# A change to a kernel

A Trainium2 kernel in raw Bass. Each change is traced through the code before it is run; then its result is given, and at the end why.

## The inputs

From the reference program:

~~~python
kernel_name = 'mk_xattn_ffn_d4_seqx_r8_39cdc7'
~~~

The reference program's inputs, by name, type and shape:

~~~text
x: float32 [8, 256, 128]
ctx_2048: float32 [8, 256, 256]
mask_BxS2_if0: int32 [8, 256]
mask_BxS2_fk1: float32 [8, 256]
L0_xattn_Wq: float32 [128, 1024]
L0_xattn_Wkv: float32 [256, 2048]
L0_xattn_null_kv: float32 [2, 64]
L0_xattn_Wout: float32 [1024, 128]
L0_xattn_ln_scale: float32 [128]
L0_xattn_ln_bias: float32 [128]
L0_ffn_W_r: float32 [128, 128]
L0_ffn_W_k: float32 [128, 128]
L0_ffn_W_v: float32 [128, 128]
L0_ffn_mu_r: float32 [128]
L0_ffn_mu_k: float32 [128]
L1_xattn_W_in: float32 [128, 128]
L1_xattn_b_in: float32 [128]
L1_xattn_g_res: float32 [128]
L1_xattn_g_init: float32 [256]
L1_ffn_weight: float32 [128, 128]
L1_ffn_aux_weight1: float32 [128, 128]
L1_ffn_aux_weight2: float32 [128, 128]
L1_ffn_bias: float32 [128]
L2_xattn_w_qkv: float32 [384, 128]
L2_xattn_w_proj: float32 [128, 128]
L2_xattn_b_proj: float32 [128]
L2_ffn_router_w: float32 [8, 128]
L2_ffn_w1_w: float32 [8, 512, 128]
L2_ffn_w1_b: float32 [8, 512]
L2_ffn_w2_w: float32 [8, 128, 512]
L2_ffn_w2_b: float32 [8, 128]
L2_ffn_wg_w: float32 [8, 512, 128]
L2_ffn_wg_b: float32 [8, 512]
L3_xattn_W_src: float32 [256, 256]
L3_xattn_b_src: float32 [256]
L3_xattn_W_tgt: float32 [128, 128]
L3_xattn_b_tgt: float32 [128]
L3_xattn_W_out: float32 [128, 256]
L3_xattn_b_out: float32 [128]
L3_ffn_router_w: float32 [128, 8]
L3_ffn_router_b: float32 [8]
L3_ffn_sw1: float32 [128, 256]
L3_ffn_sb1: float32 [256]
L3_ffn_sw2: float32 [256, 128]
L3_ffn_sb2: float32 [128]
L3_ffn_rw1: float32 [8, 128, 256]
L3_ffn_rb1: float32 [8, 256]
L3_ffn_rw2: float32 [8, 256, 128]
L3_ffn_rb2: float32 [8, 128]
~~~

## The kernel

This version passes the check below. Parts that the changes do not touch are left out, as marked.

~~~python
from contextlib import ExitStack
import numpy as np
import concourse.bass as bass
from concourse import mybir
F32 = mybir.dt.float32
F32R = mybir.dt.float32r
BF16 = mybir.dt.bfloat16
I32 = mybir.dt.int32
ALU = mybir.AluOpType
ACT = mybir.ActivationFunctionType
AX = mybir.AxisListType
P = 128
B, T, D = 8, 256, 128
CTX = 256
PAIRS = B // 2
TT = T // P
NT = 2 * TT
N = 2 * T
EPS = 1e-5
EPS_OUT = 1e-6
GH = 4
RING = 3
H0, D0 = 16, 64
H2, D2 = 16, 8
H3, D3 = 8, 16
NE = 8
F2 = 512
FT2 = F2 // P
F3 = 256
FT3 = F3 // P
E3 = NE + 1
NEG = -1.0e30
SLOT2, SLOT3 = 32, 64
MASKROW = 48
MROW = P - 1
class Attn:
    def __init__(self, name, groups_of_batch, halves, scale, srow):
        self.name, self.gpb, self.halves, self.scale, self.srow = name, groups_of_batch, halves, scale, srow
        self.groups = 2 * groups_of_batch
        self.items = GH * halves
        self.keys = 2 * P * halves
A0 = Attn("L0", H0 // GH, 1, float(D0) ** -0.5, D0)
A2 = Attn("L2", H2 // GH, 2, float(D2) ** -0.5, MROW)
A3 = Attn("L3", H3 // GH, 1, float(D3) ** -0.5, MROW)
def order(a):
    for q in range(2):
        yield "project", 0, q
        yield "take", 0, q
    for q in range(2):
        yield "split", 0, q
    yield "before", 0, 0
    yield from (("scores", 0, c) for c in range(GH))
    yield "project", 1, 0
    yield "take", 1, 0
    yield "turn", 0, 0
    yield "project", 1, 1
    yield "take", 1, 1
    for q in range(2):
        yield "split", 1, q
    late = []
    for u in range(a.groups):
        near, far = u + 1 < a.groups, u + 2 < a.groups
        for k in range(4):
            if near and k < 2:
                yield "scores", u + 1, 2 * k
            if far and k == 3:
                yield "project", u + 2, 1
            if near and k == 2:
                yield "turn", u + 1, 0
            for n in range(k * a.items // 4, (k + 1) * a.items // 4):
                yield "exp", u, n
                if n == k * a.items // 4:
                    if near and k < 2:
                        yield "scores", u + 1, 2 * k + 1
                    if far and k == 2:
                        yield "take", u + 2, 0
                if late and (late[0][0] != "values" or n % GH == 1):
                    yield late.pop(0)
                    if late and late[0][0] == "tail" and late[0][2] == 0:
                        yield late.pop(0)
                if n % GH == GH - 1:
                    late.append(("values", u, n // GH))
                    if n == a.items - 1 and u % a.gpb == a.gpb - 1:
                        late += [("tail", u // a.gpb, phase) for phase in range(3)]
            if far and k == 1:
                yield "project", u + 2, 0
            if far and k == 2:
                yield "split", u + 2, 0
            if far and k == 3:
                yield "take", u + 2, 1
                yield "split", u + 2, 1
    yield from late
EARLY = [("wq0", H0 * D0), ("ident", P), ("wk0", 2 * H0 * D0), ("wv0", 2 * H0 * D0),
         ("tri", 2 * T), ("decay", 2 * T), ("iota", T), ("srow", 2), ("nkcol", 1), ("esum", 4 * 32),
         ("nullv", H0 // 2 * P), ("wout0", H0 // 2 * D), ("sel0", H0 // 2 * P), ("wcT", D),
         ("a1", D), ("a2", D)]
LATE = [("wr", D), ("wk", D), ("wv", D), ("mu", 2), ("win", D), ("gres", 1),
        ("wq2", 4 * P), ("wk2", 4 * P), ("perm2", 4 * P), ("wv2", D), ("wp2", 2 * D), ("rt2", NE),
        ("bg2", NE * FT2), ("b12", NE * FT2), ("gb", 9), ("b2e", D), ("etri", NE * NE),
        ("wq3", 4 * P), ("wk3", 2 * 4 * P), ("bq3", 4), ("bk3", 4), ("msel", 4), ("wv3", 2 * D),
        ("wox3", D), ("wo3", 2 * D), ("rt3", NE), ("fw1", E3 * F3), ("fb1", E3 * FT3),
        ("fw2", E3 * FT3 * D), ("fb2", D)]
ROWS = [("nk", D0), ("ls0", D), ("lb0", D), ("ginit", D), ("bin", D), ("bff1", D), ("bp2", D),
        ("bv3", D), ("bo3", D), ("rb3", NE), ("sb2", D)]
SCRATCH = ("tri", "nullv", "wcT", "a1", "a2")
def signals():
    s = {}
    s.update(w_early=0, w_late=0, rows=0, pl=0, pre_dve=0, pre_pe=0, pre_act=0, pre_pool=0)
# ... lines 109 to 112 left out
    s.update(p_ss=1, p_rp=1, p_hp=1, p_eq=1, p_bd=1, p_bds=1, p_pb=1, p_g=1, p_dep=1, p_deps=1,
             p_pd=1, p_pds=1)
    for a in (A0, A2, A3):
        g, n = a.groups, a.name
        s.update({f"{n}proj": 2 * g, f"{n}score": 8 * g, f"{n}max": 8 * g, f"{n}mt": g, f"{n}mte": g,
                  f"{n}mrow": 16 * g, f"{n}st": a.items * g, f"{n}p": a.items * g,
                  f"{n}pv": a.halves * g})
    s.update(L0act=2 * 2 * A0.groups, L0qkr=2 * A0.groups, L0v=8, L0ve=8, L0o=A0.groups, L0oe=A0.groups,
             L0nul=2, L0pn=2, L0rr=2, L0r=8, L0rm=8, L0y=2, L0ys=2, L0yr=2, L0yx=2, L0init=1, xlb=1)
    s.update(f_a=1, f_r=1, f_k=1, f_rp=1, f_kp=1, f_th=1, f_kr=1, f_ka=1, f_v=1)
# ... lines 123 to 125 left out
    s.update(L3tm=2 * A3.groups, L3bp=2 * A3.groups,
             L3k=2 * A3.groups, L3q=GH * A3.groups, L3v=1, L3vt=1, L3ve=1, L3mask=1, L3xb=1)
    for n in ("L2", "L3"):
        s.update({f"{n}oe": 2, f"{n}tn": 2, f"{n}on": 2, f"{n}tb": 2, f"{n}ont": 2, f"{n}y": 2,
                  f"{n}yx": 2})
# ... lines 131 to 135 left out
    s.update(w_in0=64, w_in1=64, sb2x=1)
    return s
def program(nc, t, steps):
    sig = signals()
    sig.update(dve=steps[0], pool=steps[1])
    made = {}
    with ExitStack() as ctx:
        def sb(name, shape, dt=F32, where=None):
            return (where or ctx).enter_context(nc.sbuf_tensor(name + "_sb", shape, dt))
        S = {n: ctx.enter_context(nc.semaphore(n + "_sem")) for n in sig}
# ... lines 146 to 193 left out
        def region():
            return ExitStack()
# ... lines 196 to 227 left out
        bank = [ctx.enter_context(nc.psum_tensor(f"bank{i}", [P, 512], F32)) for i in range(8)]
        SB_, TB, OB, PJ, PX = bank[0:2], bank[2:4], bank[4:6], bank[6], bank[7]
        def turn(eng, it):
            base = {}
            for k in sorted({sig[n] for n in sig if sig[n]}):
                base[k] = eng.alloc_register(f"base{k}")
                eng.reg_alu(base[k], it, k, ALU.mult)
            return base, eng.alloc_register("count")
        def count(eng, regs, name, n=None, cut=False):
            base, value = regs
            n = sig[name] if n is None else n
            assert 0 < n <= sig[name], (name, n)
            eng.reg_add(value, base[sig[name]], n)
            if cut:
                eng.wait_ge(S[name], 1)
            return value
        def four(ap):
            return ap.rearrange("p (n d) -> p n d", n=NT)
        block = ctx.enter_context(nc.Block())
        def stack_row(a, u):
            if a is A0:
                return qk0[D0:D0 + 1, u % RING, :, 0, 0:T], mT[:, :]
            q = q2 if a is A2 else q3
            return q[MROW:MROW + 1, u % RING, :, :].bitcast(F32), mTr[:, :].bitcast(F32)
        @block.sync
        def _(sp):
            def load_pair(i, first):
                sp.dma_start(xin[:, :, :], t["x"][i].rearrange("p (n d) -> p n d", n=NT)).then_inc(S["x_in"], 16)
                sp.dma_start(ctxT[:, :, :, :], t["ctxT"][i].rearrange("p (k b j) -> p k b j", k=2, b=2)).then_inc(S["ctx_in"], 16)
                sp.dma_start(ctxN[:, :, :], t["ctxN"][i].rearrange("p (n d) -> p n d", n=NT)).then_inc(S["ctx_in"], 16)
                sp.dma_start(maskB[:, :], t["maskrow"][i].broadcast_to([P, N])).then_inc(S["ctx_in"], 16)
                sp.dma_start(maskC[:, :], t["maskcol"][i]).then_inc(S["ctx_in"], 16)
# ... lines 260 to 269 left out
                def at_cut(name, n=None):
                    return count(sp, regs, name, n, cut=True)
                def rows_of_maxima(a):
                    for u in range(a.groups):
                        sp.wait_ge(S[a.name + "mte"], at_cut(a.name + "mte", u + 1))
                        dst, src = stack_row(a, u)
                        sp.dma_start(dst, src).then_inc(S[a.name + "mrow"], 16)
                def expert(e):
                    if e >= 2:
                        sp.wait_ge(S["g_y"], at_cut("g_y", FT2 * (e - 1)))
                    sp.dma_start(stream[:, e % 2, :, :], t["experts"][e].rearrange("p (k f) -> p k f", k=3))\
                      .then_inc(S[f"w_in{e % 2}"], 16)
# ... lines 282 to 298 left out
        def _(pe):
# ... lines 300 to 315 left out
            with pe.Fori(0, PAIRS) as it:
                regs = turn(pe, it)
                def at(name, n=None):
                    return count(pe, regs, name, n)
                def norm_transposes(part):
                    for n in range(NT):
                        pe.wait_ge(S["xn"], at("xn", NT * part + n + 1))
                        m = pe.transpose(PX[:, n * P:(n + 1) * P], xn[:, n, :], ident[:, :])
                    m.then_inc(S["tr"], 1)
# ... lines 325 to 341 left out
                def depool_2():
                    pe.wait_ge(S["p_bds"], at("p_bds"))
                    for b in range(2):
                        for q in range(TT):
                            m = mm(SB_[1][:, b * T:(b + 1) * T], bds[:, b * TT + q, :], trib[:, q, :],
                                   start=(b == q == 0), stop=(q == 1), skip_group_check=True)
                    m.then_inc(S["p_pb"], 1)
                def depool_3():
                    pe.wait_ge(S["p_g"], at("p_g"))
                    pe.wait_ge(S["p_deps"], at("p_deps"))
                    for b in range(2):
                        for q in range(TT):
                            for s in range(TT):
                                m = mm(TB[1][:, (b * TT + q) * P:(b * TT + q + 1) * P],
                                       gsel[:, s, b, q * P:(q + 1) * P], dep[:, b * TT + s, :],
                                       start=(b == q == s == 0), stop=(s == 1), skip_group_check=True)
                    m.then_inc(S["p_pd"], 1)
                def project0(u, q):
                    b, pair = u // A0.gpb, 2 * (u % A0.gpb) + q
                    cols = slice(pair * P, (pair + 1) * P)
                    n = 2 * u + q
                    if n:
                        pe.wait_ge(S["L0act"], at("L0act", 2 * n))
                        pe.wait_ge(S["L0qkr"], at("L0qkr", n))
                    mm(PJ[:, 0:T], w["wq0"][:, cols], xnT[:, b * T:(b + 1) * T], start=True, stop=True)
                    for k in range(2):
                        m = mm(PJ[:, T:2 * T], w["wk0"][:, k * H0 * D0:][:, cols], ctxT[:, k, b, :],
                               start=(k == 0), stop=(k == 1), skip_group_check=True)
                    m.then_inc(S["L0proj"], 1)
                def project2(u, q):
                    b, s = u // A2.gpb, u % A2.gpb
                    if 2 * u + q:
                        pe.wait_ge(S["L2k"], at("L2k", u)) if q == 0 else pe.wait_ge(S["L2q"], at("L2q", GH * (u + 1)))
                    sl = slice(s * P, (s + 1) * P)
                    if q == 0:
                        m = mm(PJ[:, 0:T], w["wq2"][:, sl], xnT[:, b * T:(b + 1) * T], start=True, stop=True)
                    else:
                        mm(PJ[:, 0:T], w["perm2"][:, sl], ctxT[:, 0, b, :], start=True, stop=True)
                        m = mm(PJ[:, T:2 * T], w["wk2"][:, sl], xnT[:, b * T:(b + 1) * T],
                               start=True, stop=True, skip_group_check=True)
                    m.then_inc(S["L2proj"], 1)
                def project3(u, q):
                    b, s = u // A3.gpb, 2 * (u % A3.gpb) + q
                    n = 2 * u + q
                    if n:
                        pe.wait_ge(S["L3tm"], at("L3tm", n))
                    mm(PJ[:, 0:T], w["wq3"][:, s * P:(s + 1) * P], xnT[:, b * T:(b + 1) * T], start=True, stop=True)
                    for k in range(2):
                        m = mm(PJ[:, T:2 * T], w["wk3"][:, (k * 4 + s) * P:(k * 4 + s + 1) * P], ctxT[:, k, b, :],
                               start=(k == 0), stop=(k == 1), skip_group_check=True)
                    m.then_inc(S["L3proj"], 1)
                def scores(a, u, c):
                    for i in range(TT):
                        n = 8 * u + TT * c + i
                        if n >= 2:
                            pe.wait_ge(S[a.name + "max"], at(a.name + "max", n - 1))
                        dst = SB_[n % 2]
                        if a is A0:
                            if i == 0 and c % 2 == 0:
                                pe.wait_ge(S["L0qkr"], at("L0qkr", 2 * u + c // 2 + 1))
                            rows = slice(D0 * (c % 2), D0 * (c % 2 + 1))
                            m = mm(dst[:, 0:T + 2], qkr0[rows, u % 2, c // 2, 0, i * P:(i + 1) * P],
                                   qkr0[rows, u % 2, c // 2, 1, :],
                                   start=True, stop=True)
                        elif a is A2:
                            if i == 0 and c == 0:
                                pe.wait_ge(S["L2q"], at("L2q", GH * (u + 1)))
                                pe.wait_ge(S["L2k"], at("L2k", u + 1))
                            m = mm(dst[:, :], q2[0:MROW, u % RING, c, i * P:(i + 1) * P], k2[0:MROW, u % RING, :],
                                   start=True, stop=True)
                        else:
                            if i == 0 and c % 2 == 0:
                                pe.wait_ge(S["L3q"], at("L3q", 2 * (2 * u + c // 2 + 1)))
                                pe.wait_ge(S["L3k"], at("L3k", 2 * u + c // 2 + 1))
                            m = mm(dst[:, 0:T], q3[0:MROW, u % RING, c, i * P:(i + 1) * P],
                                   k3[0:MROW, u % RING, c // 2, :], start=True, stop=True)
                        m.then_inc(S[a.name + "score"], 1)
                def turn_maxima(a, u):
                    pe.wait_ge(S[a.name + "max"], at(a.name + "max", 8 * (u + 1)))
                    if u:
                        pe.wait_ge(S[a.name + "mte"], at(a.name + "mte", u))
                    if a is A0 and u == a.gpb + 1:
                        pe.wait_ge(S["L0yx"], at("L0yx", 1))
                    for i in range(TT):
                        src = nmS[:, u // a.gpb, i, u % a.gpb:P:32] if a is A0 else nm[:, u % 2, i, :]
                        m = pe.transpose(PX[0:GH, i * P:(i + 1) * P], src, ident[:, :])
                    m.then_inc(S[a.name + "mt"], 1)
                def scores_T(a, u, h, c):
                    n = a.items * u + GH * h + c
                    if n >= 2:
                        pe.wait_ge(S[a.name + "p"], at(a.name + "p", n - 1))
                    if h == c == 0:
                        pe.wait_ge(S[a.name + "mrow"], at(a.name + "mrow", 16 * (u + 1)))
                    dst = TB[n % 2]
                    for j in range(2):
                        key = slice((2 * h + j) * P, (2 * h + j + 1) * P)
                        if a is A0:
                            k, q = qk0[0:D0 + 1, u % RING, c, 1, key], qk0[0:D0 + 1, u % RING, c, 0, 0:T]
                        elif a is A2:
                            k, q = k2[:, u % RING, key], q2[:, u % RING, c, :]
                        else:
                            k, q = k3[:, u % RING, c // 2, key], q3[:, u % RING, c, :]
                        m = mm(dst[:, j * T:(j + 1) * T], k, q, start=(j == 0), stop=(j == 1), skip_group_check=True)
                    m.then_inc(S[a.name + "st"], 1)
                def values(a, u, h):
                    pe.wait_ge(S[a.name + "p"], at(a.name + "p", a.items * u + GH * (h + 1)))
                    b, g = u // a.gpb, u % a.gpb
                    buf = (a.halves * u + h) % 2
                    if a is A0:
                        if u:
                            pe.wait_ge(S["L0oe"], at("L0oe", u))
# ... lines 453 to 460 left out
                        m.then_inc(S["L0o"], 1)
                        if b and g == 0:
                            pe.wait_ge(S["L0rm"], at("L0rm", 4))
                        for j in range(2):
                            for c in range(GH):
                                m = mm(OB[1][32 * c:32 * c + 32, 0:T], w["esum"][:, g * 32:(g + 1) * 32],
                                       pbuf[:, buf, c, j * T:(j + 1) * T],
                                       start=(g == j == 0), stop=(g == a.gpb - 1 and j == 1), skip_group_check=True)
                        m.then_inc(S["L0pv"], 1)
                        return
                    if b and g == h == 0:
                        pe.wait_ge(S[a.name + "oe"], at(a.name + "oe", 1))
                    vv = v2 if a is A2 else v3
                    of_set = H2 // (2 * GH) if a is A2 else 1
                    s, first = g // of_set, g % of_set == 0
                    for j in range(2):
                        for c in range(GH):
                            m = mm(OB[0][32 * c:32 * c + 32, s * T:(s + 1) * T], vv[:, b, 2 * h + j, GH * g + c, :],
                                   pbuf[:, buf, c, j * T:(j + 1) * T], start=(first and h == j == 0),
                                   stop=(g % of_set == of_set - 1 and h == a.halves - 1 and j == 1),
                                   skip_group_check=True)
                    m.then_inc(S[a.name + "pv"], 1)
                def finish0(b):
                    pe.wait_ge(S["L0mte"], at("L0mte", A0.gpb * (b + 1) if b else A0.gpb + 1))
                    mm(PX[:, 0:T], wn0[:, :], xnT[:, b * T:(b + 1) * T], start=True, stop=False, skip_group_check=True)
                    for i in range(TT):
                        m = mm(PX[:, i * P:(i + 1) * P], nmS[:, b, i, :], ident[:, :], start=False, stop=(i == 1),
                               skip_group_check=True)
                    m.then_inc(S["L0nul"], 1)
                    pe.wait_ge(S["L0rr"], at("L0rr", b + 1))
                    for q in range(4):
                        dst = PX if q % 2 == 0 else OB[1]
                        if q >= 2:
                            pe.wait_ge(S["L0rm"], at("L0rm", 4 * b + q - 1))
                        for k in range(2):
                            m = mm(dst[:, k * T:(k + 1) * T], w["sel0"][:, (2 * q + k) * P:(2 * q + k + 1) * P],
                                   rr[:, :], start=(k == 0), stop=(k == 1), skip_group_check=True)
                        m.then_inc(S["L0r"], 1)
                    pe.wait_ge(S["L0rm"], at("L0rm", 4 * b + 4))
                    for i in range(TT):
                        for q in range(H0 // 2):
                            mm(PX[:, i * P:(i + 1) * P], oT0[:, q, i * P:(i + 1) * P], w["wout0"][:, q * D:(q + 1) * D],
                               start=(i == q == 0), stop=False, skip_group_check=True)
                        m = mm(PX[:, i * P:(i + 1) * P], pn[:, i * P:(i + 1) * P], nvw[:, :], start=False, stop=True,
                               skip_group_check=True)
                    m.then_inc(S["L0y"], 1)
                def finish(a, b, phase):
                    n = a.name
                    if phase == 0:
                        pe.wait_ge(S[n + "oe"], at(n + "oe", b + 1))
                        if b:
# ... lines 512 to 516 left out
                        m.then_inc(S[n + "tn"], 1)
                    elif phase == 1:
                        pe.wait_ge(S[n + "on"], at(n + "on", b + 1))
                        for k in range(NT):
                            m = pe.transpose(OB[1][:, k * P:(k + 1) * P], on[:, k, :], ident[:, :])
                        m.then_inc(S[n + "tb"], 1)
                    else:
                        pe.wait_ge(S[n + "ont"], at(n + "ont", b + 1))
                        wo = w["wp2"] if a is A2 else w["wo3"]
                        for i in range(TT):
                            dst = OB[1][:, i * P:(i + 1) * P]
# ... lines 528 to 533 left out
                        m.then_inc(S[n + "y"], 1)
                def attention(a, project, before, tail):
                    for step, u, n in order(a):
                        if step == "project":
                            project(u, n)
                        elif step == "scores":
                            scores(a, u, n)
                        elif step == "before":
                            before()
                        elif step == "turn":
                            turn_maxima(a, u)
                        elif step == "exp":
                            scores_T(a, u, n // GH, n % GH)
                        elif step == "values":
                            values(a, u, n)
                        elif step == "tail":
                            tail(u, n)
                def values0():
                    n = 0
                    for b in range(2):
# ... lines 554 to 564 left out
                def values2():
                    for n in range(NT):
                        m = mm(TB[0][:, n * P:(n + 1) * P], xnT[:, n * P:(n + 1) * P], w["wv2"][:, :],
                               start=(n == 0), stop=True, skip_group_check=True)
                    m.then_inc(S["L2v"], 1)
                    pe.wait_ge(S["L2ve"], at("L2ve", 4))
                    pe.wait_ge(S["L2ext"], at("L2ext"))
                def values3():
                    for n in range(NT):
                        for k in range(2):
                            m = mm(TB[0][:, n * P:(n + 1) * P], ctxT[:, k, n // TT, (n % TT) * P:(n % TT + 1) * P],
                                   w["wv3"][:, k * D:(k + 1) * D], start=(n == k == 0), stop=(k == 1),
                                   skip_group_check=True)
                    m.then_inc(S["L3v"], 1)
                    pe.wait_ge(S["L3ve"], at("L3ve"))
                def tokens_by(lhs, wgt, dst, name):
                    for n in range(NT):
                        m = mm(dst[:, n * P:(n + 1) * P], lhs[:, n * P:(n + 1) * P], wgt, start=(n == 0), stop=True,
                               skip_group_check=True)
                    m.then_inc(S[name], 1)
                def route(part, n, rt_):
                    pe.wait_ge(S["xT"], at("xT", part + 1))
                    for k in range(NT):
                        m = mm(PJ[:, k * NE:(k + 1) * NE], xnT[:, k * P:(k + 1) * P], rt_[:, :], start=(k == 0),
                               stop=True, skip_group_check=True)
                    m.then_inc(S[n + "lg"], 1)
                def gate_bias(n, b2):
                    pe.wait_ge(S[n + "gate"], at(n + "gate"))
                    for k in range(NT):
                        m = pe.transpose(PX[0:NE, k * P:(k + 1) * P], gates[:, k, :], ident[:, :])
                    m.then_inc(S[n + "gt"], 1)
                    pe.wait_ge(S[n + "gts"], at(n + "gts"))
                    for k in range(NT):
                        m = mm(PJ[:, k * P:(k + 1) * P], gT[:, k * P:(k + 1) * P], b2, start=(k == 0), stop=True,
                               skip_group_check=True)
                    m.then_inc(S[n + "bias"], 1)
                depool_1()
                norm_transposes(0)
                depool_2()
                pe.wait_ge(S["xT"], at("xT", 1))
                pe.wait_ge(S["L0init"], at("L0init"))
                depool_3()
                pe.wait_ge(S["p_pds"], at("p_pds"))
                attention(A0, project0, values0, lambda b, phase: finish0(b) if phase == 0 else None)
                norm_transposes(1)
                pe.wait_ge(S["w_late"], 16 * len(LATE))
                pe.wait_ge(S["f_k"], at("f_k"))
                mm(TB[0][:, :], w["wk"][:, :], xk, start=True, stop=True).then_inc(S["f_kp"], 1)
                pe.wait_ge(S["f_r"], at("f_r"))
                tokens_by(xr, w["wr"][:, :], SB_[0], "f_rp")
                pe.wait_ge(S["f_ka"], at("f_ka"))
                tokens_by(ka, w["wv"][:, :], SB_[1], "f_v")
                norm_transposes(2)
                pe.wait_ge(S["xT"], at("xT", 3))
                pe.wait_ge(S["L1w"], at("L1w"))
                tokens_by(xnT, win[:, :], SB_[0], "L1y")
                norm_transposes(3)
                pe.wait_ge(S["xT"], at("xT", 4))
                tokens_by(xnT, wc[:, :], SB_[1], "L1fy")
                norm_transposes(4)
                pe.wait_ge(S["xT"], at("xT", 5))
                pe.wait_ge(S["L2init"], at("L2init"))
                attention(A2, project2, values2, lambda b, phase: finish(A2, b, phase))
                norm_transposes(5)
                route(5, "L2", w["rt2"])
                def expert_out2(n):
                    e, f = n // FT2, n % FT2
                    pe.wait_ge(S["g_h"], at("g_h", n + 1))
                    if f == 0 and e >= 2:
                        pe.wait_ge(S["g_ty"], at("g_ty", e - 1))
                    for k in range(NT):
                        m = mm(OB[e % 2][:, k * P:(k + 1) * P], hb[:, n % 3, k * P:(k + 1) * P],
                               stream[:, e % 2, 2, f * P:(f + 1) * P], start=(f == 0 and k == 0), stop=(f == FT2 - 1),
                               skip_group_check=True)
                    m.then_inc(S["g_y"], 1)
# ... lines 640 to 662 left out
                def expert_out3(n):
                    e, f = n // FT3, n % FT3
                    pe.wait_ge(S["h_h"], at("h_h", n + 1))
                    if f == 0 and e >= 2:
                        pe.wait_ge(S["h_ty"], at("h_ty", e - 1))
                    for k in range(NT):
                        m = mm(OB[e % 2][:, k * P:(k + 1) * P], hb[:, n % 3, k * P:(k + 1) * P],
                               w["fw2"][:, n * D:(n + 1) * D], start=(f == 0 and k == 0), stop=(f == FT3 - 1),
                               skip_group_check=True)
                    m.then_inc(S["h_y"], 1)
# ... lines 673 to 683 left out
        def _(act):
# ... lines 685 to 687 left out
            with act.Fori(0, PAIRS) as it:
                regs = turn(act, it)
                def at(name, n=None):
                    return count(act, regs, name, n)
                def norm_out(part):
                    act.wait_ge(S["tr"], at("tr", part + 1))
                    f(xnT[:, :], PX[:, :], ACT.Copy).then_inc(S["xT"], 1)
                def turned(a, u):
                    act.wait_ge(S[a.name + "mt"], at(a.name + "mt", u + 1))
                    if u:
                        act.wait_ge(S[a.name + "mrow"], at(a.name + "mrow", 16 * u))
                    f((mT if a is A0 else mTr)[:, :], PX[0:GH, 0:T], ACT.Copy).then_inc(S[a.name + "mte"], 1)
                def exps(a, u, n):
                    k = a.items * u + n
                    act.wait_ge(S[a.name + "st"], at(a.name + "st", k + 1))
                    j = a.halves * u + n // GH
                    if n % GH == 0 and j >= 2:
                        act.wait_ge(S[a.name + "pv"], at(a.name + "pv", j - 1))
                    f(pbuf[:, j % 2, n % GH, :], TB[k % 2][:, :], ACT.Exp, scale=a.scale).then_inc(S[a.name + "p"], 1)
                def take0(u, q):
                    n = 2 * u + q
                    act.wait_ge(S["L0proj"], at("L0proj", n + 1))
                    if u >= RING:
                        act.wait_ge(S["L0st"], at("L0st", A0.items * (u - RING + 1)))
                    for c in range(2):
                        f(qk0[0:D0, u % RING, 2 * q + c, :, 0:T],
                          PJ[64 * c:64 * c + 64, :].rearrange("p (k t) -> p k t", k=2), ACT.Copy)\
                            .then_inc(S["L0act"], 1)
                def take2(u, q):
                    gb = w["gb"]
                    n = 2 * u + q
                    act.wait_ge(S["L2proj"], at("L2proj", n + 1))
                    if n >= 2:
                        act.wait_ge(S["L2q"], at("L2q", GH * u)) if q == 0 else act.wait_ge(S["L2k"], at("L2k", u))
                    if q == 0:
                        f(bpart[0][:, 0:T], PJ[:, 0:T], ACT.Copy, scale=gb[:, 0:1]).then_inc(S["L2bp"], 1)
                    else:
                        f(bpart[1][:, :], PJ[:, :], ACT.Identity, scale=gb[:, 2:3], bias=gb[:, 8:9])\
                            .then_inc(S["L2bp"], 1)
                def take3(u, q):
                    gb = w["gb"]
                    n = 2 * u + q
                    masked = (tmp, tmp2)[n % 2]
                    act.wait_ge(S["L3tm"], at("L3tm", n + 1))
                    if n >= 2:
                        act.wait_ge(S["L3k"], at("L3k", n - 1))
                    f(bpart[n % 2][:, 0:T], masked[:, 0:T], ACT.Copy, scale=gb[:, 4:5])
                    f(bpart[n % 2][:, T:2 * T], masked[:, T:2 * T], ACT.Copy, scale=gb[:, 6:7])\
                        .then_inc(S["L3bp"], 1)
                def attention(a, take, before, tail):
                    for step, u, n in order(a):
                        if step == "take":
                            take(u, n)
                        elif step == "before":
                            before()
                        elif step == "turn":
                            turned(a, u)
                        elif step == "exp":
                            exps(a, u, n)
                        elif step == "tail":
                            tail(u, n)
                def v0_out():
                    for n in range(0, 8, 2):
                        act.wait_ge(S["L0v"], at("L0v", n + 1))
                        b, j, h = n // 4, n // 2 % 2, n % 2
                        if n:
                            act.wait_ge(S["L0ve"], at("L0ve", n))
                        f(v0[:, b, j, h * 512:(h + 1) * 512], TB[n % 2][:, :], ACT.Copy).then_inc(S["L0ve"], 1)
                def v2_out():
                    act.wait_ge(S["L2v"], at("L2v"))
                    for b in range(2):
                        for k in range(2):
                            dst = v2[:, b, 2:4, :, 9 * k:9 * k + D2].rearrange("p j (s k c) d -> p j s k c d", s=2, k=2)[:, :, :, k]
                            src = TB[0][:, b * T:(b + 1) * T].rearrange("p (j s k c d) -> p j s k c d", j=2, s=2, k=2, c=4)[:, :, :, k]
                            f(dst.rearrange("p j s c d -> p (j s) c d"), src.rearrange("p j s c d -> p (j s) c d"),
                              ACT.Copy).then_inc(S["L2ve"], 1)
                def tail0(b, phase):
                    if phase:
                        return
                    act.wait_ge(S["L0nul"], at("L0nul", b + 1))
                    if b:
                        act.wait_ge(S["L0y"], at("L0y", b))
                    f(pn[:, :], PX[:, 0:T], ACT.Exp, scale=A0.scale).then_inc(S["L0pn"], 1)
                def tail(a):
                    n = a.name
                    def run(b, phase):
                        if phase == 0:
                            act.wait_ge(S[n + "pv"], at(n + "pv", a.halves * a.gpb * (b + 1)))
                            f(oe, OB[0][:, :], ACT.Copy).then_inc(S[n + "oe"], 1)
                        if phase == 1:
                            act.wait_ge(S[n + "tb"], at(n + "tb", b + 1))
                            f(ont, four(OB[1][:, :]), ACT.Copy).then_inc(S[n + "ont"], 1)
                    return run
                act.wait_ge(S["ctx_in"], at("ctx_in"))
                for n, unused in enumerate((xnT[:, 0:CTX], xnT[:, CTX:2 * CTX], pn[:, :], rr[:, :])):
# ... lines 783 to 787 left out
                f(dep, four(TB[0][:, :]), ACT.Copy).then_inc(S["p_deps"], 1)
                attention(A0, take0, v0_out, tail0)
                norm_out(1)
                act.wait_ge(S["f_kp"], at("f_kp"))
# ... lines 792 to 798 left out
                norm_out(4)
                attention(A2, take2, v2_out, tail(A2))
                norm_out(5)
                def route(n):
                    act.wait_ge(S[n + "dl"], at(n + "dl"))
                    f(ex[:, :, :], lg[:, :, :], ACT.Exp).then_inc(S[n + "ex"], 1)
                def gates_out(n):
                    act.wait_ge(S[n + "gt"], at(n + "gt"))
                    f(gT[:, :], PX[0:NE, :], ACT.Copy).then_inc(S[n + "gts"], 1)
                route("L2")
                for n in range(NE * FT2):
                    act.wait_ge(S["g_zg"], at("g_zg", n + 1))
# ... lines 811 to 827 left out
        def _(dve):
# ... lines 829 to 859 left out
            with dve.Fori(0, PAIRS) as it:
                regs = turn(dve, it)
                def at_cut(name, n=None):
                    return count(dve, regs, name, n, cut=True)
                def at(name, n=None):
                    return count(dve, regs, name, n)
                def mark(ins):
                    made["dve"] += 1
                    ins.then_inc(S["dve"], 1)
                    return made["dve"]
                def after(k):
                    dve.wait_ge(S["dve"], at_cut("dve", k))
                def link(ins):
                    after(mark(ins))
                def norm(part, src):
                    for n in range(NT):
                        k = mark(v.bn_stats(st6[:, n, :], src[:, n, :]))
                    after(k)
                    for n in range(NT):
                        m = v.bn_aggr(mv[:, n, :], st6[:, n, :])
                    m.then_inc(S["mv"], 1)
                    dve.wait_ge(S["rs"], at("rs", part + 1))
                    for n in range(NT):
                        v.tensor_scalar(xn[:, n, :], src[:, n, :], mv[:, n, 0:1], rs[:, n:n + 1], ALU.subtract,
                                        ALU.mult).then_inc(S["xn"], 1)
                    dve.wait_ge(S["xn"], at_cut("xn", NT * (part + 1)))
# ... lines 886 to 899 left out
                def round0(u, q):
                    n = 2 * u + q
                    dve.wait_ge(S["L0act"], at("L0act", 2 * (n + 1)))
                    if n == 0:
                        dve.wait_ge(S["L0init"], at("L0init"))
                    if u >= 2:
                        dve.wait_ge(S["L0score"], at("L0score", 8 * (u - 1)))
                    v.tensor_copy(qkr0[:, u % 2, q, :, 0:T], PJ[:, :].rearrange("p (k t) -> p k t", k=2))\
                        .then_inc(S["L0qkr"], 1)
                def q_low(q_, c, rows, x_, scale, high, signal):
                    v.scalar_tensor_tensor(q_[rows, c, :], x_[rows, 0:T], scale[rows, :], high[rows, 0:T].bitcast(F32),
                                           ALU.mult, ALU.add).then_inc(S[signal], 1)
                def split2(u, q):
                    gb = w["gb"]
                    dve.wait_ge(S["L2bp"], at("L2bp", 2 * u + q + 1))
                    if u >= RING:
                        dve.wait_ge(S["L2st"], at("L2st", A2.items * (u - RING + 1)))
                    if q == 0:
                        for c in range(GH):
                            q_low(q2[:, u % RING], c, slice(SLOT2 * c, SLOT2 * (c + 1)), PJ, gb[:, 1:2], bpart[0], "L2q")
                    else:
                        v.scalar_tensor_tensor(k2[:, u % RING, :], PJ[:, :], gb[:, 3:4], bpart[1][:, :].bitcast(F32),
                                               ALU.mult, ALU.add).then_inc(S["L2k"], 1)
                def mask3(u, q):
                    b, n = u // A3.gpb, 2 * u + q
                    s = 2 * (u % A3.gpb) + q
                    masked = (tmp, tmp2)[n % 2]
                    dve.wait_ge(S["L3proj"], at("L3proj", n + 1))
                    if n >= 2:
                        dve.wait_ge(S["L3q"], at("L3q", 2 * n - 2))
                    v.scalar_tensor_tensor(masked[:, 0:T], PJ[:, 0:T], w["bq3"][:, s:s + 1], mqk[:, b, 0, :], ALU.add,
                                           ALU.mult)
                    v.scalar_tensor_tensor(masked[:, T:2 * T], PJ[:, T:2 * T], w["bk3"][:, s:s + 1], mqk[:, b, 1, :],
                                           ALU.add, ALU.mult).then_inc(S["L3tm"], 1)
                def split3(u, q):
# ... lines 935 to 938 left out
                    if u >= RING:
                        dve.wait_ge(S["L3st"], at("L3st", A3.items * (u - RING + 1)))
                    v.scalar_tensor_tensor(k3[:, u % RING, q, :], masked[:, T:2 * T], gb[:, 7:8],
                                           bpart[n % 2][:, T:2 * T].bitcast(F32), ALU.mult, ALU.add)\
                        .then_inc(S["L3k"], 1)
                    for c in range(2):
                        q_low(q3[:, u % RING], 2 * q + c, slice(SLOT3 * c, SLOT3 * (c + 1)), masked, gb[:, 5:6],
                              bpart[n % 2], "L3q")
                def attention(a, take, split, before, out, tail):
                    for step, u, n in order(a):
                        if step == "take":
                            take(u, n)
                        elif step == "split":
                            split(u, n)
                        elif step == "scores":
                            maxima(a, u, n)
                        elif step == "before":
                            before()
                        elif step == "values":
                            out(u)
                        elif step == "tail":
                            tail(u, n)
                def v0_out():
                    for n in range(1, 8, 2):
                        dve.wait_ge(S["L0v"], at("L0v", n + 1))
                        dve.wait_ge(S["L0ve"], at("L0ve", n))
                        b, j, h = n // 4, n // 2 % 2, n % 2
                        v.tensor_copy(v0[:, b, j, h * 512:(h + 1) * 512], TB[n % 2][:, :]).then_inc(S["L0ve"], 1)
                def out0(u):
                    dve.wait_ge(S["L0o"], at("L0o", u + 1))
                    if u == A0.gpb:
                        dve.wait_ge(S["L0y"], at("L0y", 1))
                    g = u % A0.gpb
                    v.tensor_copy(oT0[:, 2 * g:2 * g + 2, :], OB[0][:, :].rearrange("p (k t) -> p k t", k=2))\
                        .then_inc(S["L0oe"], 1)
                def tail0(b, phase):
                    if phase:
                        return
                    dve.wait_ge(S["L0pn"], at("L0pn", b + 1))
                    dve.wait_ge(S["L0pv"], at("L0pv", A0.gpb * (b + 1)))
                    if b:
                        dve.wait_ge(S["L0r"], at("L0r", 4 * b))
                    link(v.tensor_tensor(rr[:, :], OB[1][:, 0:T], pn[:, :], ALU.add))
                    link(v.reciprocal(rr[:, :], rr[:, :]))
                    v.tensor_tensor(pn[:, :], pn[:, :], rr[:, :], ALU.mult).then_inc(S["L0rr"], 1)
                    dve.wait_ge(S["L0oe"], at("L0oe", A0.gpb * (b + 1)))
                    for q in range(4):
                        dve.wait_ge(S["L0r"], at("L0r", 4 * b + q + 1))
                        src = PX if q % 2 == 0 else OB[1]
                        o = oT0[:, 2 * q:2 * q + 2, :]
                        v.tensor_tensor(o, src[:, :].rearrange("p (k t) -> p k t", k=2), o, ALU.mult)\
                            .then_inc(S["L0rm"], 1)
                    dve.wait_ge(S["L0y"], at("L0y", b + 1))
                    for i in range(TT):
                        k = mark(v.bn_stats(st6[:, i, :], PX[:, i * P:(i + 1) * P]))
                    after(k)
                    for i in range(TT):
                        m = v.bn_aggr(mv[:, i, :], st6[:, i, :])
                    m.then_inc(S["L0ys"], 1)
                    dve.wait_ge(S["L0yr"], at("L0yr", b + 1))
                    for i in range(TT):
                        xt = x[:, b * TT + i, :]
                        link(v.tensor_scalar(xt, PX[:, i * P:(i + 1) * P], mv[:, i, 0:1], rs[:, i:i + 1], ALU.subtract,
                                             ALU.mult))
                        link(v.tensor_tensor(xt, xt, r["ls0"][:, :], ALU.mult))
                        m = v.tensor_tensor(xt, xt, xb[:, b * TT + i, :], ALU.add)
                    m.then_inc(S["L0yx"], 1)
                def tail(a):
                    n = a.name
                    def output(b):
                        dve.wait_ge(S[n + "y"], at(n + "y", b + 1))
                        if b == 0:
                            dve.wait_ge(S[n + "xb"], at(n + "xb"))
                        xs = x[:, b * TT:(b + 1) * TT, :]
                        m = v.tensor_tensor(xs, OB[1][:, 0:T].rearrange("p (i d) -> p i d", i=TT),
                                            xb[:, b * TT:(b + 1) * TT, :], ALU.add)
                        m.then_inc(S[n + "yx"], 1)
                    def run(b, phase):
                        if phase == 1:
                            return
                        if phase == 2:
                            output(b)
                            return
# ... lines 1022 to 1035 left out
                def v3_out():
                    dve.wait_ge(S["L3v"], at("L3v"))
                    v.tensor_tensor(gl[:, 0, :].rearrange("p (n d) -> p n d", n=NT), four(TB[0][:, :]),
                                    r["bv3"][:, None, :].broadcast_to([P, NT, D]), ALU.add).then_inc(S["L3vt"], 1)
                    dve.wait_ge(S["ctx_in"], at("ctx_in"))
                    dve.wait_ge(S["L2init"], at("L2init"))
                    dve.wait_ge(S["L3vt"], at_cut("L3vt"))
                    for n in range(NT):
                        m = v.tensor_scalar(v3[:, n // TT, n % TT, :, 0:D3],
                                            gl[:, 0, n * D:(n + 1) * D].rearrange("p (h d) -> p h d", h=H3),
                                            maskC[:, n:n + 1], None, ALU.mult)
                    m.then_inc(S["L3ve"], 1)
# ... lines 1048 to 1125 left out
                def weigh(n, e, bank_, sem_y, y_n, sem_ty, sem_acc, gated=True):
                    dve.wait_ge(S[sem_y], at(sem_y, y_n))
                    if e >= 2:
                        dve.wait_ge(S[sem_acc], at(sem_acc, e - 1))
                    dst = (tmp, tmp2)[e % 2]
                    if gated:
                        m = v.tensor_tensor(four(dst[:, :]), four(bank_[:, :]),
                                            gates[:, :, e:e + 1].broadcast_to([P, NT, D]), ALU.mult)
                    else:
                        m = v.tensor_copy(dst[:, :], bank_[:, :])
                    m.then_inc(S[sem_ty], 1)
# ... lines 1137 to 1167 left out
        def _(pool):
            g = nc.gpsimd
            made["pool"] = 0
            def bcast(row):
                return row[:, None, :].broadcast_to([P, NT, D])
            def pads0(behind):
                g.memset(qk0[0:D0, :, :, 0, T:T + 2], 0.0)
                for k in range(RING):
                    g.tensor_copy(qk0[0:D0, k, :, 1, T:T + 2], w["nkcol"][0:D0, :, None].broadcast_to([D0, GH, 2]))
                for k in range(2):
                    m = g.tensor_copy(qkr0[:, k, :, 1, T:T + 2], w["nkcol"][:, :, None].broadcast_to([P, 2, 2]))
                behind(m)
                g.memset(qk0[D0:D0 + 1, :, :, 1, :], 1.0).then_inc(S["L0init"], 1)
# ... lines 1181 to 1183 left out
            def first(ins):
                ins.then_inc(S["pre_pool"], 1)
                pool.wait_ge(S["pre_pool"], 1)
# ... lines 1187 to 1190 left out
            with pool.Fori(0, PAIRS) as it:
                regs = turn(pool, it)
                def at(name, n=None):
                    return count(pool, regs, name, n, cut=True)
                def link(ins):
                    made["pool"] += 1
                    ins.then_inc(S["pool"], 1)
                    pool.wait_ge(S["pool"], at("pool", made["pool"]))
                def inv_std(src, dst, scale, eps, signal, k=1):
                    n = dst.shape[1]
                    link(g.tensor_scalar(rt[:, 0:n], src, scale, eps, ALU.mult, ALU.add))
                    g.tensor_tensor(dst, rt[:, 0:n], half[:, 0:n], ALU.pow).then_inc(S[signal], 1)
                    pool.wait_ge(S[signal], at(signal, k))
                def norm(part, scale=1.0, eps=EPS):
                    pool.wait_ge(S["mv"], at("mv", part + 1))
                    inv_std(mv[:, :, 1], rs[:, :], scale, eps, "rs", part + 1)
                def tail0(b):
                    pool.wait_ge(S["L0ys"], at("L0ys", b + 1))
                    inv_std(mv[:, 0:TT, 1], rs[:, 0:TT], 1.0, EPS_OUT, "L0yr", b + 1)
# ... lines 1210 to 1304 left out
    step = 1e-3
# ... lines 1306 to 1353 left out
        at = 32 * cc + 9 * (u % 2)
# ... lines 1355 to 1392 left out
        at = 32 * (h % GH)
# ... lines 1394 to 1419 left out
STEPS = (83, 20)
def kernel(**inputs):
    import concourse.bacc as bacc
    from concourse.bass_utils import run_bass_kernel_spmd
    nc = bacc.Bacc("TRN2", target_bir_lowering=False, num_devices=1)
    arrays, t = {}, {}
    for name, a in layouts(inputs).items():
        arrays["in_" + name] = a
        t[name] = nc.dram_tensor("in_" + name, a.shape, mybir.dt.from_np(a.dtype), kind="ExternalInput").ap()
    t["out"] = nc.dram_tensor("out_0", (PAIRS, P, NT * D), F32, kind="ExternalOutput").ap()
    program(nc, t, STEPS)
    got = run_bass_kernel_spmd(nc, [arrays], core_ids=[0]).results[0]["out_0"]
    return got.reshape(PAIRS, P, 2, TT, D).transpose(0, 2, 3, 1, 4).reshape(B, T, D)
~~~

## The check

Each version is built for the chip and then run in the instruction-level simulator with its race detector on. The run must end, and the outputs must be finite and agree with the reference within bounds. A version can fail by a data race, a semaphore race, a deadlock, NaN or inf, wrong values, a read of memory that it has not written, or a refusal by the build. The simulator fills memory that was never written with NaN and refuses most reads of bytes that still belong to an earlier tile.

## Change 1, to the kernel above

~~~diff
--- before.py
+++ after.py
@@ -60,36 +60,33 @@
     late = []
     for u in range(a.groups):
         near, far = u + 1 < a.groups, u + 2 < a.groups
-        for k in range(4):
-            if near and k < 2:
-                yield "scores", u + 1, 2 * k
-            if far and k == 3:
-                yield "project", u + 2, 1
-            if near and k == 2:
-                yield "turn", u + 1, 0
-            for n in range(k * a.items // 4, (k + 1) * a.items // 4):
+        for step in STEPS_OF[a.name].split():
+            kind, n = step[:-1], int(step[-1])
+            if kind == "exp":
                 yield "exp", u, n
-                if n == k * a.items // 4:
-                    if near and k < 2:
-                        yield "scores", u + 1, 2 * k + 1
-                    if far and k == 2:
-                        yield "take", u + 2, 0
-                if late and (late[0][0] != "values" or n % GH == 1):
-                    yield late.pop(0)
-                    if late and late[0][0] == "tail" and late[0][2] == 0:
-                        yield late.pop(0)
                 if n % GH == GH - 1:
                     late.append(("values", u, n // GH))
                     if n == a.items - 1 and u % a.gpb == a.gpb - 1:
                         late += [("tail", u // a.gpb, phase) for phase in range(3)]
-            if far and k == 1:
-                yield "project", u + 2, 0
-            if far and k == 2:
-                yield "split", u + 2, 0
-            if far and k == 3:
-                yield "take", u + 2, 1
-                yield "split", u + 2, 1
+            elif kind == "values":
+                if late and late[0][0] == "values":
+                    yield late.pop(0)
+            elif kind == "tail":
+                if late and late[0][0] == "tail":
+                    yield late.pop(0)
+            elif kind in ("scores", "turn"):
+                if near:
+                    yield kind, u + 1, n
+            elif far:
+                yield kind, u + 2, n
     yield from late
+STEPS_OF = {
+    "L0": "scores0 exp0 scores1 exp1 scores2 scores3 project0 take0 exp2 project1 take1 turn0 values0 tail0 exp3",
+    "L2": "scores0 exp0 scores1 project0 take0 exp1 values0 tail0 split0 exp2 scores2 exp3 tail0 scores3 project1 take1 "
+          "exp4 exp5 values0 tail0 turn0 exp6 split1 exp7",
+    "L3": "scores0 exp0 scores1 project0 take0 scores2 exp1 scores3 tail0 split0 project1 take1 turn0 exp2 tail0 "
+          "values0 tail0 exp3 split1",
+}
 EARLY = [("wq0", H0 * D0), ("ident", P), ("wk0", 2 * H0 * D0), ("wv0", 2 * H0 * D0),
          ("tri", 2 * T), ("decay", 2 * T), ("iota", T), ("srow", 2), ("nkcol", 1), ("esum", 4 * 32),
          ("nullv", H0 // 2 * P), ("wout0", H0 // 2 * D), ("sel0", H0 // 2 * P), ("wcT", D),
@@ -420,7 +417,7 @@
                     pe.wait_ge(S[a.name + "max"], at(a.name + "max", 8 * (u + 1)))
                     if u:
                         pe.wait_ge(S[a.name + "mte"], at(a.name + "mte", u))
-                    if a is A0 and u == a.gpb + 1:
+                    if a is A0 and u == a.gpb + 2:
                         pe.wait_ge(S["L0yx"], at("L0yx", 1))
                     for i in range(TT):
                         src = nmS[:, u // a.gpb, i, u % a.gpb:P:32] if a is A0 else nm[:, u % 2, i, :]
@@ -481,7 +478,7 @@
                                    skip_group_check=True)
                     m.then_inc(S[a.name + "pv"], 1)
                 def finish0(b):
-                    pe.wait_ge(S["L0mte"], at("L0mte", A0.gpb * (b + 1) if b else A0.gpb + 1))
+                    pe.wait_ge(S["L0mte"], at("L0mte", A0.gpb * (b + 1) if b else A0.gpb + 2))
                     mm(PX[:, 0:T], wn0[:, :], xnT[:, b * T:(b + 1) * T], start=True, stop=False, skip_group_check=True)
                     for i in range(TT):
                         m = mm(PX[:, i * P:(i + 1) * P], nmS[:, b, i, :], ident[:, :], start=False, stop=(i == 1),
~~~

### Trace

1. The diff, hunk by hunk.
 - `order(a)`, main loop: the arithmetic over `k` is replaced by a walk over `STEPS_OF[a.name].split()`. It decides the program order on PE, ACT and DVE for A0, A2 and A3. It touches pbuf (2 slots), PJ, PX, SB_, TB, OB and the semaphores of each attention.
 - The emission of `late`: a "values" token pops only if the head of the list is "values". A "tail" token pops only if the head is "tail".
 - `STEPS_OF`: three strings. "L0" has one values token and one tail token per group and no split tokens.
 - `turn_maxima`: the wait on `L0yx` moves from u = 5 to u = 6 for A0 (gpb = 4). PX is the bank concerned.
 - `finish0`: for b = 0 the wait on `L0mte` rises from 5 to 6.

2. Name lookup and token parsing. `STEPS_OF` is defined at module level below `order`. It is read only when the generator runs, so the name exists by then. `step[:-1]` and `int(step[-1])` give for example ("scores", 0). Names "L0", "L2" and "L3" match `Attn.name`. This closes at once.

3. Are all steps of the old order still produced? For A0 each group yields scores 0..3 and turn 0 (for u+1), project and take 0 and 1 (for u+2), and exp 0..3. The closing `yield from late` emits any values or tail not yet popped, so the number of these calls is unchanged. What is gone is "split" for units 2..7 of A0. On DVE, `attention` calls `take(u, n)` for "take" and `split(u, n)` for "split". The call that binds `round0` to one of the two for A0 is in left-out lines, so this point cannot be settled. If `round0` were bound to split, `L0qkr` would stop at 4 and the kernel would already hang there. The rest of the trace assumes the favourable binding, take.

4. Projection ring, A0. `project0(u+2, 0)` waits `L0act` and `L0qkr` for the previous projection. Token order is project0 take0 exp2 project1 take1, so ACT `take0` and DVE `round0` of q = 0 stand before project q = 1 on every engine. `round0` for unit u+2 waits `L0score` at 8(u+1), the scores of unit u, which PE issued during group u-1. No cycle here.

5. The PX handover at batch 0. At u = 4 the turn token (unit 5) precedes "values0 tail0". PE issues `turn_maxima(A0, 5)`, and u = 5 differs from gpb + 2 = 6, so it does not wait on `L0yx`. ACT's `turned(5)` raises `L0mte` to 6. `finish0(0)` waits for 6, so the copy of PX[0:GH] is complete before PX is overwritten. `turn_maxima(6)`, in group 5, waits `L0yx` ≥ 1, after DVE's last read of PX in `tail0(0)`. The two constants match the new position of turn.

6. Walk of `late` for A0: items = 4, groups = 8, gpb = 4. Token order at the end of a group: "values0 tail0 exp3".
 - u = 0: values0 finds nothing; exp3 appends values(0).
 - u = 1: values0 pops values(0); exp3 appends values(1).
 - u = 2, u = 3: pop values(1), then values(2). At the end of u = 3, `u % a.gpb == 3`, so the list is [values(3), tail phase 0, tail phase 1, tail phase 2].
 - u = 4: values0 pops values(3); tail0 pops phase 0; exp3 appends values(4). List: [phase 1, phase 2, values(4)].
 - u = 5: values0 sees a tail at the head and pops nothing; tail0 pops phase 1; exp3 appends values(5). List: [phase 2, values(4), values(5)].
 - u = 6: values0 again pops nothing; tail0 pops phase 2; exp3 appends values(6).
 - u = 7: values0 pops values(4); tail0 finds values(5) at the head and pops nothing.
 
 Phases 1 and 2 do nothing for A0 (`if phase == 0 else None` on PE, `if phase: return` on ACT and DVE), yet they occupy the head of the list for two groups. In the old order the tails were popped within group 4.

7. Does the two-slot pbuf bear this delay? The line in `exps` is `if n % GH == 0 and j >= 2: act.wait_ge(S["L0pv"], at("L0pv", j - 1))`, written there with `a.name + "pv"`; for A0 j = u.
 - u = 2: waits pv ≥ 1, values(0), issued in group 1. Met.
 - u = 5: waits pv ≥ 4, values(3), issued in group 4. Met.
 - u = 6: waits pv ≥ 5, values(4). By the walk, PE issues values(4) only in group 7.
 
 `values` for A0 increments `L0pv` once per call, and values(0..3) have brought it to 4.

8. Can PE reach group 7 while ACT stands at exps(6, 0)? `scores_T` numbers n = 4u + c, and `if n >= 2: pe.wait_ge(... "p" ..., n - 1)`.
 - exp0 of u = 6: n = 24 waits L0p ≥ 23. Exps 0..23 are finished, so L0p = 24. Passes.
 - exp1: n = 25 waits L0p ≥ 24. Passes.
 - exp2: n = 26 waits L0p ≥ 25. The 25th increment comes from exps(6, 0), which ACT has not started.
 
 PE therefore stops at scores_T 26 in group 6. values(4) lies behind it in PE's own instruction stream, after exp3 of group 6 and most of group 7. ACT waits on PE for L0pv 5, and PE waits on ACT for L0p 25.

9. Could another source free the pair? The only printed increment of `L0pv` is `m.then_inc(S["L0pv"], 1)` in `values`, and the only one of `L0p` is in `exps`. DVE and the DMA queue add to neither. On the first trip of `Fori` every base register is zero, so the numbers above are exact and no earlier surplus can exist. The cycle does not depend on timing: both waits stand in the program order of one engine each.

10. Is the hang met before some other fault? Within groups 0..5, DVE's `tail0(0)` waits `L0pn`, `L0pv` 4, `L0r` and `L0y`. All come from PE and ACT steps at or before tail phase 0 of group 4. out0(3) has set `L0oe` to 4 beforehand. The slot of qk0 used by `take0` is guarded by `L0st`, and the mT row by `L0mrow`. No unordered access shows in the printed lines up to there.

11. A2 and A3, briefly. In A2, at u = 4 the tails leave after exp1, exp3 and exp5, and values(4, 0) waits until u = 5 after exp1. exps(5, 0) needs pv ≥ 9, which is values(4, 0). PE reaches it before scores_T 42, which is the first to need that exp. No cycle there. In A3 (gpb = 2), three tail tokens per group drain phases 1 and 2 in group 3 before its values token. Only "L0" has a single tail token and so cannot drain the two empty phases.

12. Weighing. The certain fault is the wait cycle in the first attention of the first pair: ACT at exps(6, 0) waiting for L0pv 5, PE at scores_T 26 waiting for L0p 25. If the unseen binding made `round0` a split step, the result would also be a hang, only earlier. The rewritten PX waits hold. The forecast is a deadlock.

Verdict before the run: it deadlocks (chance of passing: 3 in 100).

### Result

The version deadlocked.

~~~text
DeadlockException: Deadlock detected!
simulate(): machine quiescent with 15 timeline(s) still parked — deadlock:
  Core 0: PE waits for ACT, ACT waits for PE.
  The program has branches, so an instruction said to be still to come may never run.
  Core 0: PE is stuck at I-1022 (Matmult, kernel.py:441): L0p_sem (Sem138) is 24 and must be >= 25. ACT I-3125 (Activation, kernel.py:703) adds 1 on each pass of its loop, and ACT is stuck in that loop at I-3308; 31 more instructions would add to it.
  Core 0: ACT is stuck at I-3308 (Activation, kernel.py:703): L0pv_sem (Sem139) is 4 and must be >= 5. PE I-612 (Matmult, kernel.py:463) adds 1 on each pass of its loop, and PE is stuck in that loop at I-1022; 7 more instructions would add to it.
  Core 0: PL is stuck at I-5840 (TensorScalarPtr, kernel.py:1198): L0ys_sem (Sem170) is 1 and must be >= 2. DVE I-4488 (BNStatsAggregate, kernel.py:993) adds 1 on each pass of its loop, and DVE is stuck in that loop at I-4569; 1 more instruction would add to it.
  Core 0: DVE is stuck at I-4569 (RegisterAlu, just before kernel.py:969): L0o_sem (Sem162) is 4 and must be >= 5. PE I-604 (Matmult, kernel.py:454
~~~

## Trying a fix

Steps 6 to 8 found this: with one `tail0` per group in the "L0" string, phases 1 and 2 hold `late` past unit 6. ACT's `exps(6, 0)` has `L0pv_sem` 4 and needs 5, while PE's `scores_T` has `L0p_sem` 24 and needs 25. All three phases must leave in group 4.

~~~diff
--- before.py
+++ after.py
@@ -82,5 +82,5 @@
     yield from late
 STEPS_OF = {
-    "L0": "scores0 exp0 scores1 exp1 scores2 scores3 project0 take0 exp2 project1 take1 turn0 values0 tail0 exp3",
+    "L0": "scores0 exp0 scores1 exp1 scores2 scores3 project0 take0 exp2 project1 take1 turn0 values0 tail0 tail0 tail0 exp3",
     "L2": "scores0 exp0 scores1 project0 take0 exp1 values0 tail0 split0 exp2 scores2 exp3 tail0 scores3 project1 take1 "
           "exp4 exp5 values0 tail0 turn0 exp6 split1 exp7",
~~~

In group 4 the three tail tokens pop all phases after values(3), so group 5 issues values(4) before ACT needs `L0pv` 5 in group 6. Phases 1 and 2 emit nothing for A0, so no count changes, and `turn_maxima(6)` still follows `finish0(0)`. The walks for A2 and A3 show values always in time. The remaining risk is a hazard first reached now, likely in left-out tail or maxima lines whose neighbours moved. Chance of passing: 85 in 100.

The patched version passed the check.

The run confirms that the string edit cures the fault in the simulator; the patched version was not run on a chip. In the cause, "All three phases must leave in group 4" is too strong for the two empty phases: phases 1 and 2 need only leave before group 5's `values0`. Phase 0 must leave before group 5's `turn0`, because `turn_maxima(6)` waits there on `L0yx`, which follows `finish0(0)`; it already left in group 4. No overlap or part of the change is given up. By the same walk, shortening `range(3)` to one phase for A0 would serve too.

## Why change 1 failed

`late[0][0] == "values"` lets a values step leave only from the head of the list, so each queued tail phase, an empty one included, needs its own token before a values token can pop the values step queued behind it. The rule comes from the code; the message shows the two waits that it leaves unmet.

The kernel before change 1 popped one entry after each exp once a tail was at the head, so all three had left within group 4 and values(4) followed in group 5.

Each wait sits in its own engine's program order, and the Trainium skill's debugging page lists unsatisfiable semaphore waits as a kernel-level cause of hangs; a chip would hang too (not run).

The trace in hindsight. Steps 6 to 8 decided it, and they hold on recount. Step 3 left open whether `round0` is bound to take, in left-out lines. The result settles it: the failing run got past unit 1, and a split binding would have stopped `L0qkr` at 4. Step 11's lag in A2 recounts as harmless: values(4, 0) comes before scores_T 42. The failing run never reached A2; the patched version ran through A2 and A3 and passed, which bears step 11 out. No second fault showed.

To carry over. When a generated schedule pops a FIFO by kind from fixed tokens, walk the list past the batch boundary and count the entries, empty ones included, against the tokens per group; then compare the delay of the blocked step with the number of buffer slots.
